# A change to a kernel

A Trainium2 kernel in raw Bass. Each change is traced through the code before it is run; then its result is given, and at the end why.

## The inputs

From the reference program:

~~~python
kernel_name = 'mk_perceiver_d2_seqx_r8_da69f1'
~~~

The reference program's inputs, by name, type and shape:

~~~text
x: float32 [2, 128, 128]
ctx_1024: float32 [2, 2048, 128]
mask_Bx1xSxS2_ff0: float32 [2, 1, 128, 2048]
L0_xattn_wq: float32 [128, 16, 8]
L0_xattn_wk: float32 [128, 16, 8]
L0_xattn_wv: float32 [128, 16, 8]
L0_xattn_wo: float32 [16, 8, 128]
L0_attn_W_dq: float32 [64, 128]
L0_attn_W_uq: float32 [128, 64]
L0_attn_W_dkv: float32 [64, 128]
L0_attn_W_uk: float32 [128, 64]
L0_attn_W_uv: float32 [128, 64]
L0_attn_W_o: float32 [128, 128]
L0_ffn_W: float32 [8, 128, 128]
L0_ffn_b: float32 [8, 128]
L0_ffn_logits: float32 [8]
L0_ffn_u: float32 [8]
L1_xattn_Wq: float32 [128, 128]
L1_xattn_Wk: float32 [128, 128]
L1_xattn_Wv: float32 [128, 128]
L1_xattn_Wo: float32 [128, 128]
L1_xattn_bo: float32 [128]
L1_attn_attn_w: float32 [384, 128]
L1_attn_attn_b: float32 [384]
L1_attn_out_w: float32 [128, 128]
L1_attn_out_b: float32 [128]
L1_ffn_router_weight: float32 [16, 128]
L1_ffn_e_bias: float32 [16]
L1_ffn_gate_w: float32 [16, 64, 128]
L1_ffn_up_w: float32 [16, 64, 128]
L1_ffn_down_w: float32 [16, 128, 64]
L1_ffn_sh_gate_w: float32 [128, 128]
L1_ffn_sh_up_w: float32 [128, 128]
L1_ffn_sh_down_w: float32 [128, 128]
~~~

## The kernel

This version passes the check below. Parts that the changes do not touch are left out, as marked.

~~~python
from contextlib import ExitStack
import numpy as np
import concourse.bass as bass
from concourse import mybir
F32 = mybir.dt.float32
BF16 = mybir.dt.bfloat16
U16 = mybir.dt.uint16
U32 = mybir.dt.uint32
I32 = mybir.dt.int32
ALU = mybir.AluOpType
ACT = mybir.ActivationFunctionType
AX = mybir.AxisListType
P = 128
B = 2
H = 16
HD = P // H
SK = 2048
NP = H // 2
NN = NP * B
KB = SK // P
PARTS = 3
# ... lines 22 to 32 stand in the diff
FB = E * 64 // P
FB1 = FB + 1
# ... lines 35 to 40 left out
PK_A = dict(x=0, wk0=256, ident=384, wq0=512, wv0=640, wo0=768)
PK_A1_W = 512
# ... lines 43 to 50 stand in the diff
PK_R_W = 544
# ... lines 52 to 62 stand in the diff
            return ctx.enter_context(nc.sbuf_tensor(name, shape, dt))
        sems = {}
        def S(name):
            if name not in sems:
                sems[name] = ctx.enter_context(nc.semaphore(name))
            return sems[name]
        bank = ctx.enter_context(nc.psum_tensor("bank", [P, 8, 512], F32))
        kscr = nc.dram_tensor("k_scratch", (2, B, PARTS, H, HD, SK), BF16, kind="Internal").ap()
# ... lines 71 to 75 left out
        ctxT_s = sb("ctxT_s", [P, B * SK])
        mask_s = sb("mask_s", [P, B, SK])
# ... lines 78 to 84 stand in the diff
        kpair = [sb(f"kpair{i}", [P, SK], BF16) for i in range(U)]
        q_rows = sb("q_rows", [P, NP, B * P], BF16)
# ... lines 87 to 91 left out
        m_rows = [sb(f"m_rows{i}", [P, P], BF16) for i in range(2)]
# ... lines 93 to 108 left out
        kexp = dead_v[:, 0:B * 4 * P].rearrange("p (b j k) -> p b j k", b=B, j=4)
        qexp = dead_v[:, B * 4 * P + B * H * VP:2 * B * 4 * P + B * H * VP].rearrange("p (b g q) -> p b g q", b=B, g=4)
# ... lines 111 to 123 stand in the diff
        att = sb("att", [P, B, P])
        attT = sb("attT", [P, B * P])
# ... lines 126 to 131 left out
        gum = sb("gum", [1, 64])
        gidx = sb("gidx", [1, 8], U32)
        wsel = sb("wsel", [P, P])
        bsel = sb("bsel", [P, P])
        biases = sb("biases", [P, 3, P])
        flag_f = sb("flag_f", [P, 3])
        flag_i = sb("flag_i", [1, 1], I32)
        ones_sq = sb("ones_sq", [P, P])
# ... lines 140 to 163 left out
        def B_(k, w=P):
            return wB[:, PK_B[k]:PK_B[k] + w]
# ... lines 166 to 169 left out
        ident = A_("ident")
        ones_row = R_("ones")
        sel_o = B_("sel_o", 18)
        WK = [A_("wk0"), B_("wk1")]
        WV = [A_("wv0"), B_("wv1")]
        WQ = [A_("wq0"), B_("wq1")]
# ... lines 176 to 187 stand in the diff
            sp.dma_start(wA[:, 0:PK_A1_W], packA[:, 0:PK_A1_W]).then_inc(S("in_A"), 16)
            sp.dma_start(ctxT_s[:, 0:1024], ctxT[:, 0:1024]).then_inc(S("in_ctx0"), 16)
# ... lines 190 to 200 stand in the diff
                for kp in range(PARTS):
                    sp.dma_start(kscr[l, b, kp, :, :, t:t + SK // 2],
# ... lines 203 to 229 stand in the diff
                cross_k(0, 6 + half)
            sp.dma_start(biases[:, :, :].rearrange("p k d -> p (k d)"),
                         packR[0:1, PK_R["bo1"]:PK_R["bo1"] + 3 * P].to_broadcast([P, 3 * P])).then_inc(S("in_bias"), 16)
            sp.dma_start(wC[:, :], packC).then_inc(S("in_C"), 16)
            for n in range(8, NN):
# ... lines 235 to 241 stand in the diff
            sp.dma_start(bsel[:, :], ffnb[bass.ds(idx, 1), :].to_broadcast([P, P])).then_inc(S("in_sel"), 16)
            for half in range(2):
# ... lines 244 to 251 left out
            sp.wait_ge(S("y_ready"), 2)
            sp.dma_start(out.rearrange("b t d -> t b d"), x).then_inc(S("out_done"), 16)
            sp.wait_ge(S("out_done"), 16)
# ... lines 255 to 261 stand in the diff
            def norm(ph):
                pool.wait_ge(S(f"{ph}_var"), 1)
# ... lines 264 to 269 left out
            def split_k(l, i):
# ... lines 271 to 274 left out
                if l and i == 0:
                    pool.wait_ge(S("k_stored1"), 16 * 2 * PARTS)
                pool.tensor_copy(kparts[:, 0, cols], s_sb[:, i, :]).then_inc(S("k_pool"), 1)
# ... lines 278 to 285 left out
            def cross(l):
                g0 = NN * l
                for n in range(NN):
# ... lines 289 to 294 left out
                    pool.wait_ge(S("m_high"), g + 1)
                    pool.tensor_tensor(m3[:, :, HR + 1], negm[n % 2][:, :], m3[:, :, HR], ALU.subtract) \
# ... lines 297 to 308 stand in the diff
            pool.tensor_copy(ident_b[:, :], ident).then_inc(S("idents"), 1)
            for c in range(4):
                prep_k(0, c)
            pool.wait_ge(S("m_zero"), 2)
# ... lines 313 to 328 stand in the diff
                pool.wait_ge(S("f_weight"), f // 2 + 1)
                pool.tensor_tensor(f_h[:, f, :], f_h[:, f, :], f_c[:, f, :], ALU.mult).then_inc(S("f_scaled"), 1)
        @block.scalar
        def _(act):
            act.dma_start(wR[:, :], packR).then_inc(S("in_R"), 16)
            chain = [0]
            def link(ins):
                chain[0] += 1
                ins.then_inc(S("act_link"), 1)
                act.wait_ge(S("act_link"), chain[0])
            def copy(dst, src, scale=1.0):
                return act.activation(dst, src, ACT.Copy, scale=scale)
            def prep_k(l, c):
                act.wait_ge(S("k_proj"), 4 * l + c + 1)
                if l and c == 0:
                    act.wait_ge(S("k_stored0"), 16 * 2 * PARTS)
                copy(kparts[:, 0, c * 512:(c + 1) * 512], bank[:, k_bank(l, c), :]).then_inc(S("k_high"), 1)
            def stage_k(l, i):
                act.wait_ge(S("k_ramp"), 4 * l + i + 1)
                copy(s_sb[:, i, :], bank[:, RAMP_BANK[i], :]).then_inc(S("k_staged"), 1)
            def prep_v(l, c):
                act.wait_ge(S("v_proj"), 4 * l + c + 1)
                copy(v_all[l][:, 0, c * 4:c * 4 + 4, :, 0:HD],
                     bank[:, v_bank(l, c), :].rearrange("p (k h d) -> p k h d", k=4, h=H)).then_inc(S("v_copied"), 1)
            def side_v(l, i):
                act.wait_ge(S("v_side"), 8 * l + i + 1)
                copy(v_all[l][:, 1, 2 * i:2 * i + 2, :, 0:HD],
                     bank[:, 6, 256:512].rearrange("p (k h d) -> p k h d", k=2, h=H)).then_inc(S("v_sided"), 1)
            def norm(ph):
                act.wait_ge(S(f"{ph}_xnTp"), 1)
                copy(xnT[:, :], bank[:, 0, 0:256]).then_inc(S(f"{ph}_xnT"), 1)
            def query(l):
                act.wait_ge(S("q_proj"), l + 1)
                copy(q_parts[:, 0, :], bank[:, 1, 0:256], SCALE).then_inc(S("q_high"), 1)
            def cross(l):
# ... lines 364 to 368 left out
                def put_qe(n):
                    act.wait_ge(S("qe_rows"), g0 + n + 1)
                    copy(q_exp[n % 2][:, :], bank[:, 6, 0:P]).then_inc(S("qe_put"), 1)
                def take_o(n):
                    act.wait_ge(S("pv_done"), 4 * (g0 + n + 1))
                    copy(o_sb[n % 2][:, :], bank[:, 7, 0:P]).then_inc(S("o_taken"), 1)
                def exp_unit(n, j):
                    act.wait_ge(S("b_done"), 8 * (g0 + n) + j + 1)
                    if j % 2 == 0 and 4 * (g0 + n) + j // 2 >= 2:
                        act.wait_ge(S("pv_done"), 4 * (g0 + n) + j // 2 - 1)
                    act.activation(probs[:, j % 4, :], bank[:, 4 + j % 2, :], ACT.Exp).then_inc(S("exp_done"), 1)
# ... lines 380 to 385 stand in the diff
                for n in range(NN):
                    for j in range(8):
                        exp_unit(n, j)
                        if j == 1 and n:
# ... lines 390 to 396 stand in the diff
                take_o(NN - 1)
                act.wait_ge(S("oT_p"), l + 1)
                copy(oT[:, :], bank[:, 0, 0:256]).then_inc(S("oT"), 1)
            def self_attention(l):
                wide_q = bank[:, 1, 0:256].rearrange("p (b q) -> p b q", b=B)
                wide_k = bank[:, 2, 0:256].rearrange("p (b k) -> p b k", b=B)
                act.wait_ge(S("k_self"), l + 1)
                if l:
                    act.activation(k_s[:, :, :], wide_k, ACT.Identity, bias=B_("bk", 1)).then_inc(S("k_s"), 1)
                    act.wait_ge(S("bq_s"), 1)
                    act.activation(q_s[:, :, :], wide_q, ACT.Identity, bias=bq_s[:, :], scale=SCALE).then_inc(S("q_s"), 1)
                else:
                    copy(k_s[:, :, :], wide_k).then_inc(S("k_s"), 1)
                    copy(q_s[:, :, :], wide_q, SCALE).then_inc(S("q_s"), 1)
                act.wait_ge(S("v_self"), l + 1)
# ... lines 412 to 442 stand in the diff
            act.wait_ge(S("in_R"), 16)
            link(act.activation(gum[:, 0:8], R_("u", 8), ACT.Ln))
# ... lines 445 to 452 stand in the diff
            prep_k(0, 3)
# ... lines 454 to 464 stand in the diff
            norm("n1")
            self_attention(0)
# ... lines 467 to 476 left out
            act.activation(r_e[:, :, :], bank[:, 1, 0:2 * E].rearrange("p (b e) -> p b e", b=B),
                           ACT.Exp, scale=-1.0).then_inc(S("r_exp"), 1)
# ... lines 479 to 485 left out
            copy(combT[:, :], bank[0:PARTS * E, 2, 0:256]).then_inc(S("combT"), 1)
# ... lines 487 to 493 left out
        def _(dve):
            chain = [0]
            def link(ins):
                chain[0] += 1
                ins.then_inc(S("dve_link"), 1)
                dve.wait_ge(S("dve_link"), chain[0])
            V = nc.vector
            for i in range(2):
                V.memset(m_rows[i][:, :], 0.0).then_inc(S("m_zero"), 1)
                V.memset(v_all[i][:, :, :, :, HD:VW], 1.0).then_inc(S("v_zero"), 1)
# ... lines 504 to 519 left out
            def norm(ph, before=None, after=None):
# ... lines 521 to 526 left out
                V.tensor_scalar(ve[:, :], mv[:, :, 1], EPS, None, ALU.add).then_inc(S(f"{ph}_var"), 1)
# ... lines 528 to 533 left out
                for b in range(B):
                    V.tensor_scalar(xn[:, b, :], x[:, b, :], mv[:, b, 0:1], rstd[:, b:b + 1],
                                    ALU.subtract, ALU.mult).then_inc(S(f"{ph}_xn"), 1)
# ... lines 537 to 546 left out
            def query(l):
                dve.wait_ge(S("q_high"), l + 1)
                link(V.scalar_tensor_tensor(q_rest[:, :], bank[:, 1, 0:256], SCALE, q_parts[:, 0, :],
                                            ALU.mult, ALU.subtract))
# ... lines 551 to 556 stand in the diff
                    dve.wait_ge(S("q_placed"), l + 1)
                    V.tensor_copy(q_rows[:, 2 * k:2 * k + 2, :],
# ... lines 559 to 563 left out
                def negate(n):
                    dve.wait_ge(S("max_done"), 4 * (g0 + n + 1))
                    if g0 + n >= 2:
                        dve.wait_ge(S("m_rows"), g0 + n - 1)
                    V.tensor_reduce(negm[n % 2][:, :], mx[n % 2][:, :, :].rearrange("p w a -> p a w"), AX.X, ALU.max,
                                    negate=True).then_inc(S("neg_done"), 1)
                def divide():
                    dve.wait_ge(S("o_heads"), g0 + NN)
                    for b in range(B):
                        V.reciprocal(o_rec[:, b, :], heads_ps(b)[:, :, HD]).then_inc(S("o_rec"), 1)
# ... lines 574 to 586 left out
                for n in range(NN):
# ... lines 588 to 590 left out
                    elif l == 0:
                        prep_k(1, 1)
# ... lines 593 to 598 stand in the diff
                    elif l == 0:
                        prep_k(1, 0 if n + 1 < NN else 3)
# ... lines 601 to 607 left out
            def self_attention(l, within=None):
                heads4 = B_("hsel", 4).unsqueeze(2).to_broadcast([P, 4, P])
                def expand_k(b):
# ... lines 611 to 646 stand in the diff
                    if l:
                        link(V.tensor_tensor(o_fill[:, b, :, :], o_fill[:, b, :, :], o[:, :, 0:VW], ALU.add))
                        o = o_fill[:, b, :, :]
                    link(V.reciprocal(s_rec[:, b, :], o[:, :, HD]))
# ... lines 651 to 664 stand in the diff
                    finish(b)
# ... lines 666 to 676 left out
            def gum_sum():
                dve.wait_ge(S("gum_exp"), 1)
                V.tensor_reduce(gum[:, 32:33], gum[:, 24:32], AX.X, ALU.add).then_inc(S("gum_sum"), 1)
            dve.wait_ge(S("in_A"), 16)
            norm("n0", gum_sum)
# ... lines 682 to 700 stand in the diff
                link(V.tensor_tensor(x[:, :, :], x[:, :, :], bias.unsqueeze(1).to_broadcast([P, B, P]), ALU.add))
# ... lines 702 to 714 left out
            add_bias(biases[:, 0, :], lambda: dve.wait_ge(S("in_bias"), 16))
            cross(1)
            V.tensor_scalar(bq_s[:, :], B_("bq", 1), SCALE, None, ALU.mult).then_inc(S("bq_s"), 1)
# ... lines 718 to 762 left out
            for f in range(FB1 + 1):
                if f < FB1:
# ... lines 765 to 767 left out
                    V.scalar_tensor_tensor(f_a[:, f % 2, :], f_t[:, f, :], 1.0, bank[:, 3 + f % 4, 0:256],
                                           ALU.add, ALU.mult).then_inc(S("f_silu"), 1)
# ... lines 770 to 778 left out
        def _(pe):
            T = nc.tensor
            def mm(out_, lhsT, rhs, start=True, stop=True, **kw):
                return T.matmul(out_, lhsT=lhsT, rhs=rhs, start=start, stop=stop, **kw)
# ... lines 783 to 823 left out
            def cross(l, masked):
# ... lines 825 to 837 left out
                def a_head(n, w, a):
                    rows, keys = slice(a * HOFF, (a + 1) * HOFF), slice(w * 512, (w + 1) * 512)
# ... lines 840 to 845 left out
                def b_unit(n, j):
                    k, a = j // 2, j % 2
                    rows = slice(a * HOFF, (a + 1) * HOFF)
# ... lines 849 to 861 left out
                def pv_group(n, k):
# ... lines 863 to 867 left out
                    for t in range(4):
                        for a in range(2):
                            row = (2 * a + t % 2) * 32
# ... lines 871 to 890 left out
                for n in range(NN):
                    for k in range(4):
# ... lines 893 to 907 left out
                        if l == 0 and (n, k) in k1_at:
                            if n + 1 < NN:
                                pe.wait_ge(S("max_done"), 4 * NN)
# ... lines 911 to 917 left out
            def cross_out(l):
                pe.wait_ge(S("o_div"), B * (l + 1))
                pe.wait_ge(S("max_done"), 4 * NN * (l + 1))
# ... lines 921 to 925 left out
                if l == 0:
# ... lines 927 to 930 left out
                    mm(bank[0:64, 4, 2 * P:3 * P], B_("w_uv", 64), B_("w_oT")).then_inc(S("fold1"), 1)
# ... lines 932 to 935 left out
                if l == 0:
                    pe.wait_ge(S("fold1_c"), 1)
                    mm(bank[:, 5, 0:P], C_("w_dkv"), v_eff[:, :])
                    mm(bank[0:64, 5, P:2 * P], B_("w_uk", 64), w_gT[:, :]).then_inc(S("fold2"), 1)
            def self_attention(l):
                wq, wk, wv = (B_("aq"), B_("ak"), B_("av")) if l else (w_g[:, :], wk_eff[:, :], wv_eff[:, :])
                mm(bank[:, 1, 0:256], wq, xnT[:, :]).then_inc(S("q_self"), 1)
                if l == 0:
                    pe.wait_ge(S("fold3_c"), 1)
                mm(bank[:, 2, 0:256], wk, xnT[:, :]).then_inc(S("k_self"), 1)
                if l == 0:
                    pe.wait_ge(S("k_rest1"), 4 + 4)
                for b in range(B):
                    last = mm(bank[:, 3, b * P:(b + 1) * P], xnT[:, b * P:(b + 1) * P], wv)
# ... lines 950 to 1035 stand in the diff
                        last = T.transpose(bank[:, 3, b * P:(b + 1) * P], att[:, b, :], ident)
                    last.then_inc(S("attT_p"), 1)
                    pe.wait_ge(S("attT"), 1)
# ... lines 1039 to 1044 stand in the diff
            transpose_xn("n0")
            prep_k(0, 3)
# ... lines 1047 to 1057 left out
            mm(bank[0:1, 7, 0:1], flag_f[:, 2:3], ones_col, start=False).then_inc(S("flag_sum"), 1)
            pe.wait_ge(S("flag"), 1)
            pe.wait_ge(S("m_zero"), 2)
# ... lines 1061 to 1071 left out
            mm(bank[:, 4, 0:P], C_("w_dkv"), k_effT[:, :]).then_inc(S("fold3"), 1)
# ... lines 1073 to 1090 left out
            self_attention(1)
            norm("n5")
# ... lines 1093 to 1099 stand in the diff
                o = bank[:, 3 + f % 4, :]
                for k, c in (("gate", 0), ("up", 256)):
# ... lines 1102 to 1135 left out
def constants():
# ... lines 1137 to 1145 stand in the diff
            sel_o[t * 32 + c, t // 2, c] = 1.0
    hsel = np.zeros((P, 4), np.float32)
    qsel = np.zeros((P, 4), np.float32)
    for h in range(H):
        hsel[h * HD:(h + 1) * HD, h % 4] = 1.0
        qsel[h * HD:(h + 1) * HD, h // 4] = SCALE
    rep = np.zeros((PARTS, E, FB * P), np.uint16)
# ... lines 1153 to 1173 stand in the diff
                            f["L0_xattn_wv"].reshape(P, P), f["L0_xattn_wo"].reshape(P, P)], axis=1)
    aw = f["L1_attn_attn_w"].reshape(H, 3, HD, P)
    ab = f["L1_attn_attn_b"].reshape(H, 3, HD)
    aq, ak, av = (aw[:, i].reshape(P, P).T for i in range(3))
    bq, bk, bv = (ab[:, i].reshape(P) for i in range(3))
# ... lines 1179 to 1185 stand in the diff
    down = np.concatenate([f["L1_ffn_down_w"].transpose(0, 2, 1).reshape(E * 64, P), f["L1_ffn_sh_down_w"].T], axis=0)
    packM = np.concatenate([f["L1_ffn_gate_w"].reshape(E * 64, P).T, f["L1_ffn_sh_gate_w"].T,
                            f["L1_ffn_up_w"].reshape(E * 64, P).T, f["L1_ffn_sh_up_w"].T,
                            down.reshape(FB1, P, P).transpose(1, 0, 2).reshape(P, FB1 * P)], axis=1)
    ctxT = f["ctx_1024"].reshape(B * SK, P).T
    ins = dict(packA=packA, packB=packB, packC=packC, packR=packR, packM=packM, ffnW=f["L0_ffn_W"], ffnb=f["L0_ffn_b"],
               mask=f["mask_Bx1xSxS2_ff0"], ctxT=ctxT, selq_d=selq, rep_d=rep, cm_d=cm)
# ... lines 1193 to 1202 left out
~~~

## The check

Each version is built for the chip and then run in the instruction-level simulator with its race detector on. The run must end, and the outputs must be finite and agree with the reference within bounds. A version can fail by a data race, a semaphore race, a deadlock, NaN or inf, wrong values, a read of memory that it has not written, or a refusal by the build. The simulator fills memory that was never written with NaN and refuses most reads of bytes that still belong to an earlier tile. The race detector takes semaphore waits and drains, with what follows from them, as order. Queue order serves between TensorE's matmuls and transposes, except in the row-tile case below; on another engine it does not order a compute instruction's write after an earlier compute instruction's read, whatever the distance. It also counts as data races, when nothing orders them, two engines on one PSUM bank and 32-partition quadrant, reads included; two matmuls from different row tiles of one tiling mode into one bank and quadrant; and two Pool instructions in which different Q7 cores both read or both write the same 16 partitions, the cores being counted from each operand's start partition. A wait on an engine's compute instruction covers its earlier compute instructions. Most reads of SBUF or PSUM bytes last written under another tensor's name are refused, padding included.

## Change 1, to the kernel above

~~~diff
--- before.py
+++ after.py
@@ -22,11 +22,13 @@
 SLOTS = [(0, 0), (0, 1), (0, 2), (1, 0), (1, 1), (2, 0)]
 K_TIMES = [sum(kp == part for kp, _ in SLOTS) for part in range(PARTS)]
 K_LOADS = 2 * PARTS
+K_BASE = [sum(K_TIMES[:part]) * HD for part in range(PARTS)]
 HR = len(SLOTS) * HD
 HOFF = 64
 VW = HD + 1
 VP = 32
 Q_BANK = (0, 1, 4, 5)
+WARM = 36
 RAMP_BANK = (4, 5, 7, 4)
 U = 4
 E = 16
@@ -43,8 +45,8 @@
 PK_A_W = 896
 PK_B = dict(wk1=0, wv1=128, wq1=256, wo1=384, w_oT=512, w_uv=640, w_uk=704, aq=768, ak=896, av=1024,
             aoT=1152, router=1280, hsel=1296, qsel=1300, sel_o=1304, bq=1322, bk=1323,
-            rsel=1324, fill=1328, nfill=1329, upper=1330)
-PK_B_W = 1458
+            fill=1324, nfill=1325, upper=1326)
+PK_B_W = 1454
 PK_C = dict(w_dq=0, w_uqT=128, w_dkv=256)
 PK_C_W = 384
 PK_R = dict(u=0, logits=8, bo1=16, bv=144, bout=272, ebias=400, ones=416)
@@ -52,11 +54,10 @@
 PK_M = dict(gate=0, up=1152, down=2304)
 PK_M_W = 3456
 K1_BANK = (0, 1, 2, 3)
-A_BANK = (4, 5, 6, 7)
-T_BANK = ((0, 1, 2, 3), (4, 1, 2, 3))
-NEG_BANK = (4, 5)
-PV_BANK = (0, 6)
-BACK_BANK = (7, 5)
+S_BANK = ((4, 5, 6, 7), (0, 1, 2, 3))
+PV_BANK = (4, 0)
+BACK_BANK = (5, 1)
+SUF_BANK = 6
 def perceiver_kernel(nc, packA, packB, packC, packR, packM, ffnW, ffnb, mask, ctxT, selq_d, rep_d, cm_d, out):
     with ExitStack() as ctx:
         def sb(name, shape, dt=F32):
@@ -78,7 +79,7 @@
         selq = sb("selq", [P, 2 * PARTS * P], BF16)
         rep = sb("rep", [PARTS * E, FB * P], BF16)
         ident_b = sb("ident_b", [P, P], BF16)
-        cm = sb("cm", [P, 2, P], BF16)
+        cm = sb("cm", [P, P], BF16)
         kparts = sb("kparts", [P, PARTS, B * SK], BF16)
         k_rest = [sb(f"k_rest{i}", [P, 512]) for i in range(4)]
         v_all = [sb(f"v_all{l}", [P, B, KB, H, VW]) for l in range(2)]
@@ -111,13 +112,12 @@
         v32 = dead_v[:, B * 4 * P:B * 4 * P + B * H * VP].rearrange("p (b h w) -> p b h w", b=B, h=H)
         s_sb = sb("s_sb", [P, 2 * 4, 512])
         wide = mask_s[:, :, :].rearrange("p b (w n) -> p (b w) n", n=512)
-        o_flat = sb("o_flat", [P, B, 512])
+        o_flat = wide[:, 4:6, :]
         q_s = sb("q_s", [P, B, P])
         k_s = sb("k_s", [P, B, P])
         bq_s = sb("bq_s", [P, 1])
-        s_neg = sb("s_neg", [P, B, P])
-        s_row = sb("s_row", [P, B, 4, P])
-        suf = sb("suf", [P, B, H, VW])
+        s_neg = sb("s_neg", [P, B, 4 * (P + 1)])
+        s_row = wide[:, 6:8, :].rearrange("p b (j q) -> p b j q", j=4)
         e_fill = sb("e_fill", [P, B, H])
         o_fill = sb("o_fill", [P, B, H, VW])
         s_rec = sb("s_rec", [P, B, H])
@@ -176,12 +176,22 @@
         WO = [A_("wo0"), B_("wo1")]
         def heads_ps(b):
             return bank[:, 7 - b, 256:256 + H * 9].rearrange("p (h c) -> p h c", c=9)
+        def s_max_of(b):
+            v = s_neg[:, b, :].rearrange("p (j r) -> p j r", j=4)[:, :, 0:P]
+            return v.rearrange("p j (g r) -> p g j r", r=32)[:, :, :, 0]
         def r_bank(k):
             return 2 if k % 2 else 7
         def k_bank(l, c):
             return K1_BANK[c] if l else 4 + c
         def v_bank(l, c):
             return 7 - c % 2 if l else 2 + c % 2
+        def load_head(eng, l, p, b, u, a):
+            for kp in range(PARTS):
+                times = K_TIMES[kp]
+                row = a * HOFF + K_BASE[kp]
+                src = kscr[l, b, kp, p * 2 + a:p * 2 + a + 1, :, :].rearrange("h d t -> (h d) t")
+                src = src.unsqueeze(1).to_broadcast([HD, times, SK])
+                eng.dma_start(kpair[u][row:row + times * HD, :], src).then_inc(S(f"k_loaded{u}"), 16)
         block = ctx.enter_context(nc.Block())
         @block.sync
         def _(sp):
@@ -190,11 +200,11 @@
             sp.dma_start(wA[:, PK_A1_W:PK_A_W], packA[:, PK_A1_W:PK_A_W]).then_inc(S("in_A2"), 16)
             sp.dma_start(ctxT_s[:, 1024:2048], ctxT[:, 1024:2048]).then_inc(S("in_ctx1"), 16)
             sp.dma_start(selq[:, :].bitcast(U16), selq_d).then_inc(S("in_selq"), 16)
-            for b in range(B):
-                sp.dma_start(mask_s[:, b, :], mask[b, 0, :, :]).then_inc(S(f"in_mask{b}"), 16)
             for c in range(2, 4):
                 sp.dma_start(ctxT_s[:, c * 1024:(c + 1) * 1024], ctxT[:, c * 1024:(c + 1) * 1024]) \
                     .then_inc(S(f"in_ctx{c}"), 16)
+            for b in range(B):
+                sp.dma_start(mask_s[:, b, :], mask[b, 0, :, :]).then_inc(S(f"in_mask{b}"), 16)
             def store_k(l, b, half):
                 sp.wait_ge(S("k_low"), 8 * l + 4 * b + 2 * half + 2)
                 t = half * SK // 2
@@ -203,27 +213,22 @@
                                  kparts[:, kp, b * SK + t:b * SK + t + SK // 2]).then_inc(S(f"k_stored{b}"), 16)
             def load_k(l, p, b, u):
                 for a in range(2):
-                    row = a * HOFF
-                    for kp in range(PARTS):
-                        times = K_TIMES[kp]
-                        src = kscr[l, b, kp, p * 2 + a:p * 2 + a + 1, :, :].rearrange("h d t -> (h d) t")
-                        src = src.unsqueeze(0).to_broadcast([times, HD, SK])
-                        sp.dma_start(kpair[u][row:row + times * HD, :], src).then_inc(S(f"k_loaded{u}"), 16)
-                        row += times * HD
+                    load_head(sp, l, p, b, u, a)
             def cross_k(l, n):
                 if n % NP == 0:
                     sp.wait_ge(S(f"k_stored{n // NP}"), 16 * 2 * PARTS * (l + 1))
                 if l or n >= U:
                     sp.wait_ge(S("b_done"), 8 * (NN * l + n - U + 1))
-                elif n == 0:
-                    sp.wait_ge(S("k_ones"), U)
                 load_k(l, n % NP, n // NP, n % U)
             for half in range(2):
                 store_k(0, 0, half)
-            for n in range(2):
+            sp.wait_ge(S("k_stored0"), 16 * 2 * PARTS)
+            sp.wait_ge(S("k_ones"), U)
+            load_head(sp, 0, 0, 0, 0, 0)
+            for n in range(1, 3):
                 cross_k(0, n)
             sp.dma_start(wB[:, :], packB).then_inc(S("in_B"), 16)
-            for n in range(2, 6):
+            for n in range(3, 6):
                 cross_k(0, n)
             for half in range(2):
                 store_k(0, 1, half)
@@ -235,7 +240,7 @@
                 cross_k(0, n)
             sp.dma_start(wM[:, :], packM).then_inc(S("in_M"), 16)
             sp.dma_start(rep[:, :].bitcast(U16), rep_d).then_inc(S("in_M"), 16)
-            sp.dma_start(cm[:, :, :].rearrange("p t k -> p (t k)").bitcast(U16), cm_d).then_inc(S("in_cm"), 16)
+            sp.dma_start(cm[:, :].bitcast(U16), cm_d).then_inc(S("in_M"), 16)
             sp.wait_ge(S("idx"), 1)
             idx = sp.value_load(gidx[0:1, 0:1], min_val=0, max_val=7)
             sp.dma_start(wsel[:, :], ffnW[bass.ds(idx, 1), :, :]).then_inc(S("in_sel"), 16)
@@ -255,7 +260,6 @@
         @block.gpsimd
         def _(pool):
             pool.memset(mhalf[:, :], -0.5).then_inc(S("mhalf"), 1)
-            pool.memset(s_neg[:, :, :], 0.0).then_inc(S("neg_zero"), 1)
             two_ones = float(np.array([0x3F80, 0x3F80], np.uint16).view(np.float32)[0])
             for i in range(U):
                 pool.memset(kpair[i][:, :].bitcast(F32), two_ones).then_inc(S("k_ones"), 1)
@@ -297,12 +301,23 @@
                         .then_inc(S("m_rows"), 1)
                     if n < 4:
                         split_k(l, n)
-            def bias_v():
-                pool.wait_ge(S("v32"), 2)
-                pool.wait_ge(S("in_bias"), 16)
-                v = v32[:, :, :, 0:HD]
-                bias = biases[:, 1, :].rearrange("p (h d) -> p h d", h=H).unsqueeze(1)
-                pool.tensor_tensor(v, v, bias.to_broadcast([P, B, H, HD]), ALU.add).then_inc(S("v_biased"), 1)
+            def self_attention(l):
+                if l:
+                    pool.wait_ge(S("v32"), 2)
+                    pool.wait_ge(S("in_bias"), 16)
+                    v = v32[:, :, :, 0:HD]
+                    bias = biases[:, 1, :].rearrange("p (h d) -> p h d", h=H).unsqueeze(1)
+                    pool.tensor_tensor(v, v, bias.to_broadcast([P, B, H, HD]), ALU.add).then_inc(S("v_biased"), 1)
+                pool.wait_ge(S("q_s"), l + 1)
+                for b in range(B):
+                    pool.tensor_tensor(qexp[:, b, :, :], q_s[:, b, :].unsqueeze(1).to_broadcast([P, 4, P]),
+                                       B_("hsel", 4).unsqueeze(2).to_broadcast([P, 4, P]), ALU.mult) \
+                        .then_inc(S("qexp"), 1)
+                for w in range(8):
+                    pool.wait_ge(S("s_exp"), 8 * l + w + 1)
+                    v = s_sb[:, w, :].rearrange("p (j q) -> p j q", j=4)
+                    pool.affine_select(out=v, in_=v, compare_op=ALU.is_ge, fill=0.0, base=0, pattern=[[0, 4], [1, P]],
+                                       channel_multiplier=-1).then_inc(S("s_cut"), 1)
             pool.wait_ge(S("mhalf"), 1)
             norm("n0")
             pool.wait_ge(S("in_A"), 16)
@@ -313,16 +328,18 @@
             cross(0)
             for c in range(4):
                 prep_k(1, c)
+            pool.memset(s_neg[:, :, :], 0.0).then_inc(S("neg_zero"), 1)
             pool.wait_ge(S("pv_done"), 4 * NN)
             pool.memset(v32, 0.0).then_inc(S("v32_zero"), 1)
             pool.wait_ge(S("v32_zero"), 1)
             pool.memset(v32[:, :, :, HD:HD + 1], 1.0).then_inc(S("v32_ones"), 1)
             norm("n1")
+            self_attention(0)
             norm("n2")
             norm("n3")
             cross(1)
             norm("n4")
-            bias_v()
+            self_attention(1)
             norm("n5")
             for f in range(FB):
                 pool.wait_ge(S("f_inner"), f + 1)
@@ -380,6 +397,11 @@
                 k1_after = {(14, 7): 0, (15, 2): 1, (15, 4): 2, (15, 6): 3}
                 for k in range(2):
                     put_rows(k)
+                if l == 0:
+                    act.wait_ge(S("gum_sum"), 1)
+                    act.activation(gum[:, 33:34], gum[:, 32:33], ACT.Ln).then_inc(S("gum_lse"), 1)
+                    act.wait_ge(S("gum_lse"), 1)
+                    act.activation(gum[:, 62:63], gum[:, 33:34], ACT.Exp, scale=-1.0)
                 for i in range(4):
                     stage_k(l, i)
                 put_qe(0)
@@ -390,7 +412,7 @@
                             take_o(n - 1)
                         if j == 3 and n < NP:
                             side_v(l, n)
-                        if j == 6 and n + 1 < NN:
+                        if j == 5 and n + 1 < NN:
                             put_qe(n + 1)
                         if l == 0 and (n, j) in k1_after:
                             prep_k(1, k1_after[n, j])
@@ -412,31 +434,29 @@
                 act.wait_ge(S("v32_ones"), 1)
                 copy(v32[:, :, :, 0:HD], bank[:, 3, 0:256].rearrange("p (b h d) -> p b h d", b=B, d=HD)) \
                     .then_inc(S("v32"), 1)
-                if l:
-                    act.wait_ge(S("suf_done"), 1)
-                    copy(suf[:, :, :, :], bank[:, 0, 0:B * H * VW].rearrange("p (b h c) -> p b h c", b=B, c=VW)) \
-                        .then_inc(S("suf"), 1)
                 def exp_fill(b):
                     act.wait_ge(S("s_neg"), 2 * l + b + 1)
                     act.activation(e_fill[:, b, :].rearrange("p (g j) -> p g j", g=4),
-                                   s_neg[:, b, :].rearrange("p (g r) -> p g r", g=4)[:, :, 0:4], ACT.Exp,
+                                   s_max_of(b), ACT.Exp,
                                    bias=B_("fill", 1)).then_inc(S("e_fill"), 1)
                 def exp_group(b, g):
                     act.wait_ge(S("st_done"), 8 * l + 4 * b + g + 1)
-                    act.activation(s_sb[:, 4 * b + g, :], bank[:, T_BANK[b][g], :], ACT.Exp).then_inc(S("s_exp"), 1)
+                    act.activation(s_sb[:, 4 * b + g, :], bank[:, S_BANK[b][g], :], ACT.Exp).then_inc(S("s_exp"), 1)
                 def flat(b):
                     act.wait_ge(S("pv_self"), 8 * l + 4 * b + 4)
                     copy(o_flat[:, b, :], bank[:, PV_BANK[b], :]).then_inc(S("o_flat"), 1)
+                act.wait_ge(S("neg_t"), 2 * l + 1)
+                copy(s_row[:, 0, :, :].rearrange("p j q -> p (j q)"), bank[:, S_BANK[0][3], :]).then_inc(S("s_row"), 1)
                 if l:
                     exp_fill(0)
                 for g in range(4):
                     exp_group(0, g)
-                flat(0)
                 if l:
                     exp_fill(1)
                 for g in range(4):
                     exp_group(1, g)
-                flat(1)
+                for b in range(B):
+                    flat(b)
                 if l:
                     act.wait_ge(S("attT_p"), 1)
                     copy(attT[:, :], bank[:, 3, 0:256]).then_inc(S("attT"), 1)
@@ -445,8 +465,6 @@
             act.activation(gum[:, 8:16], gum[:, 0:8], ACT.Ln, scale=-1.0).then_inc(S("gum_ln"), 1)
             act.wait_ge(S("gum_shift"), 1)
             act.activation(gum[:, 24:32], gum[:, 16:24], ACT.Exp).then_inc(S("gum_exp"), 1)
-            act.wait_ge(S("gum_sum"), 1)
-            act.activation(gum[:, 33:34], gum[:, 32:33], ACT.Ln).then_inc(S("gum_lse"), 1)
             for c in range(3):
                 prep_k(0, c)
             norm("n0")
@@ -454,11 +472,12 @@
             query(0)
             for c in range(4):
                 prep_v(0, c)
-            act.wait_ge(S("gum_lse"), 1)
-            act.activation(gum[:, 62:63], gum[:, 33:34], ACT.Exp, scale=-1.0)
             act.wait_ge(S("in_mask1"), 16)
             act.activation(s_sb[:, 0:4, :].rearrange("p w n -> p (w n)"), mask_s[:, 1, :], ACT.Abs,
                            accum_out=flag_f[:, 1:2]).then_inc(S("mask1_sum"), 1)
+            act.wait_ge(S("k_stored0"), 16 * 2 * PARTS)
+            act.wait_ge(S("k_ones"), U)
+            load_head(act, 0, 0, 0, 0, 1)
             cross(0)
             for c in range(2):
                 prep_v(1, c)
@@ -551,6 +570,13 @@
                 link(V.tensor_copy(q_parts[:, 1, :], q_rest[:, :]))
                 V.tensor_tensor(q_parts[:, 2, :], q_rest[:, :], q_parts[:, 1, :], ALU.subtract) \
                     .then_inc(S("q_split"), 1)
+            def choose():
+                dve.wait_ge(S("gum_lse"), 1)
+                link(V.tensor_scalar(gum[:, 36:44], gum[:, 16:24], gum[:, 33:34], None, ALU.subtract))
+                dve.wait_ge(S("gum_ln"), 1)
+                link(V.tensor_tensor(gum[:, 44:52], gum[:, 36:44], gum[:, 8:16], ALU.subtract))
+                link(V.max(gum[:, 52:60], gum[:, 44:52]))
+                V.max_index(gidx[:, :], gum[:, 52:60], gum[:, 44:52]).then_inc(S("idx"), 1)
             def cross(l):
                 g0 = NN * l
                 def put_rows(k):
@@ -593,6 +619,8 @@
                         prep_k(1, 2)
                     if n + 1 < NN:
                         negate(n + 1)
+                    if l == 0 and n == 2:
+                        choose()
                     if n + 2 < NN:
                         maxima(n + 2, 0)
                         maxima(n + 2, 1)
@@ -611,36 +639,26 @@
                     dve.wait_ge(S("k_s"), l + 1)
                     V.tensor_tensor(kexp[:, b, :, :], k_s[:, b, :].unsqueeze(1).to_broadcast([P, 4, P]), heads4,
                                     ALU.mult).then_inc(S("kexp"), 1)
-                def expand_q(b):
-                    dve.wait_ge(S("q_s"), l + 1)
-                    V.tensor_tensor(qexp[:, b, :, :], q_s[:, b, :].unsqueeze(1).to_broadcast([P, 4, P]), heads4,
-                                    ALU.mult).then_inc(S("qexp"), 1)
                 def s_max(b):
                     dve.wait_ge(S("sa_done"), 2 * l + b + 1)
-                    neg = s_neg[:, b, :].rearrange("p (g r) -> p g r", g=4)[:, :, 0:4]
+                    neg = s_max_of(b)
                     if l == 0 and b == 0:
                         dve.wait_ge(S("neg_zero"), 1)
                     for i in range(2):
                         last = V.tensor_reduce(neg[:, 2 * i:2 * i + 2, :],
-                                               bank[:, 4 + 2 * i:6 + 2 * i, :].rearrange("p g (j k) -> p g j k", j=4),
+                                               bank[:, S_BANK[b][2 * i]:S_BANK[b][2 * i] + 2, :].rearrange("p g (j k) -> p g j k", j=4),
                                                AX.X, ALU.max, negate=True)
                     if l:
                         link(last)
                         last = V.tensor_scalar(neg, neg, B_("nfill", 1), None, ALU.min)
                     last.then_inc(S("s_neg"), 1)
-                def rows(b):
-                    dve.wait_ge(S("neg_t"), 2 * l + b + 1)
-                    if l:
-                        dve.wait_ge(S("st_done"), 4 * b + 4)
-                    V.tensor_tensor(s_row[:, b, :, :],
-                                    bank[:, NEG_BANK[b], 0:P].unsqueeze(1).to_broadcast([P, 4, P]),
-                                    B_("rsel", 4).unsqueeze(2).to_broadcast([P, 4, P]), ALU.mult) \
-                        .then_inc(S("s_row"), 1)
                 def finish(b):
                     if l:
                         dve.wait_ge(S("suf"), 1)
                         dve.wait_ge(S("e_fill"), b + 1)
-                        link(V.tensor_tensor(o_fill[:, b, :, :], suf[:, b, :, :],
+                        w = H * VW
+                        suf = bank[:, SUF_BANK, b * w:(b + 1) * w].rearrange("p (h c) -> p h c", c=VW)
+                        link(V.tensor_tensor(o_fill[:, b, :, :], suf,
                                              e_fill[:, b, :].unsqueeze(2).to_broadcast([P, H, VW]), ALU.mult))
                     dve.wait_ge(S("o_back"), 2 * l + b + 1)
                     o = bank[:, BACK_BANK[b], :].rearrange("p (h w) -> p h w", w=VP)
@@ -651,14 +669,12 @@
                     V.tensor_tensor(att[:, b, :].rearrange("p (h d) -> p h d", h=H), o[:, :, 0:HD],
                                     s_rec[:, b, :].unsqueeze(2).to_broadcast([P, H, HD]), ALU.mult) \
                         .then_inc(S("att"), 1)
-                expand_k(0)
-                expand_q(0)
-                expand_k(1)
-                s_max(0)
-                expand_q(1)
-                rows(0)
-                s_max(1)
-                rows(1)
+                for b in range(B):
+                    expand_k(b)
+                for b in range(B):
+                    s_max(b)
+                dve.wait_ge(S("neg_t"), 2 * l + 2)
+                V.tensor_copy(s_row[:, 1, :, :].rearrange("p j q -> p (j q)"), bank[:, S_BANK[1][3], :]).then_inc(S("s_row"), 1)
                 if within:
                     within()
                 for b in range(B):
@@ -682,19 +698,13 @@
             for c in range(4):
                 prep_k(0, c)
             query(0)
-            dve.wait_ge(S("gum_lse"), 1)
-            link(V.tensor_scalar(gum[:, 36:44], gum[:, 16:24], gum[:, 33:34], None, ALU.subtract))
             dve.wait_ge(S("in_mask0"), 16)
             V.tensor_scalar(s_sb[:, 4:8, :].rearrange("p w n -> p (w n)"), mask_s[:, 0, :], 0.0, None, ALU.not_equal,
                             ALU.add, accum_out=flag_f[:, 0:1])
             dve.wait_ge(S("mask1_sum"), 1)
             V.tensor_scalar(flag_f[:, 2:3], flag_f[:, 1:2], 0.0, None, ALU.not_equal).then_inc(S("flag_rows"), 1)
-            dve.wait_ge(S("gum_ln"), 1)
-            link(V.tensor_tensor(gum[:, 44:52], gum[:, 36:44], gum[:, 8:16], ALU.subtract))
             dve.wait_ge(S("flag_sum"), 1)
             V.tensor_copy(flag_i[:, :], bank[0:1, 7, 0:1]).then_inc(S("flag"), 1)
-            link(V.max(gum[:, 52:60], gum[:, 44:52]))
-            V.max_index(gidx[:, :], gum[:, 52:60], gum[:, 44:52]).then_inc(S("idx"), 1)
             cross(0)
             def add_bias(bias, ready):
                 ready()
@@ -950,86 +960,71 @@
                 last.then_inc(S("v_self"), 1)
                 if l == 0:
                     pe.wait_ge(S("v_copied"), 6)
-                    pe.wait_ge(S("in_cm"), 16)
+                    pe.wait_ge(S("in_M"), 48)
                 def group(g):
                     return slice(32 * g, 32 * g + 32)
-                def mask(o, t):
-                    mm(o, ident_b[:, :], cm[:, t, :].unsqueeze(1).to_broadcast([P, 4, P]), stop=False)
                 def scores(b):
+                    if b:
+                        pe.wait_ge(S("q_s"), l + 1)
+                        pe.wait_ge(S("v32"), l + 1)
                     for g in range(4):
-                        if b and g == 0:
-                            pe.wait_ge(S("s_row"), 2 * l + 1)
-                        mask(bank[:, A_BANK[g], :].rearrange("p (j k) -> p j k", j=4), 0)
+                        mm(bank[:, S_BANK[b][g], :].rearrange("p (j k) -> p j k", j=4), ident_b[:, :],
+                           cm[:, :].unsqueeze(1).to_broadcast([P, 4, P]), stop=False)
                     pe.wait_ge(S("q_s"), l + 1)
                     pe.wait_ge(S("kexp"), 2 * l + b + 1)
                     for g in range(4):
-                        last = mm(bank[:, A_BANK[g], :], q_s[group(g), b, :],
+                        last = mm(bank[:, S_BANK[b][g], :], q_s[group(g), b, :],
                                   kexp[group(g), b, :, :].rearrange("p j k -> p (j k)"), start=False)
                     last.then_inc(S("sa_done"), 1)
+                def neg_rows(b):
+                    pe.wait_ge(S("s_neg"), 2 * l + b + 1)
+                    for j in range(4):
+                        last = T.transpose(bank[:, S_BANK[b][3], j * P:(j + 1) * P],
+                                           s_neg[:, b, j * P:(j + 1) * P], ident)
+                    last.then_inc(S("neg_t"), 1)
                 def turned(b):
-                    if b == 0:
-                        pe.wait_ge(S("kexp"), 2 * l + 2)
-                        pe.wait_ge(S("v32"), l + 1)
-                        if l:
-                            pe.wait_ge(S("suf"), 1)
-                    else:
-                        pe.wait_ge(S("s_neg"), 2 * l + 2)
-                        pe.wait_ge(S("s_exp"), 8 * l + 4)
                     pe.wait_ge(S("k_s"), l + 1)
-                    for g in range(4):
-                        mask(bank[:, T_BANK[b][g], :].rearrange("p (j k) -> p j k", j=4), 1)
                     pe.wait_ge(S("qexp"), 2 * l + b + 1)
                     for g in range(4):
-                        mm(bank[:, T_BANK[b][g], :], k_s[group(g), b, :],
-                           qexp[group(g), b, :, :].rearrange("p j q -> p (j q)"), start=False, stop=False)
-                def neg_rows(b):
-                    pe.wait_ge(S("s_neg"), 2 * l + b + 1)
-                    T.transpose(bank[:, NEG_BANK[b], 0:P], s_neg[:, b, :], ident).then_inc(S("neg_t"), 1)
+                        if g == 3:
+                            pe.wait_ge(S("s_row"), 2 * l + b + 1)
+                        mm(bank[:, S_BANK[b][g], :], k_s[group(g), b, :],
+                           qexp[group(g), b, :, :].rearrange("p j q -> p (j q)"), stop=False)
                 def subtract(b):
-                    pe.wait_ge(S("s_row"), 2 * l + b + 1)
                     for g in range(4):
-                        mm(bank[:, T_BANK[b][g], :], ones_sq[group(g), :],
-                           s_row[group(g), b, :, :].rearrange("p j q -> p (j q)"), start=False) \
-                            .then_inc(S("st_done"), 1)
+                        mm(bank[:, S_BANK[b][g], :], ones_sq[group(g), :],
+                           s_row[group(g), b, :, :].rearrange("p j q -> p (j q)"), start=False)                             .then_inc(S("st_done"), 1)
                 def values(b, g):
                     if g == 0 and b == 0:
                         pe.wait_ge(S("v_biased"), 1) if l else pe.wait_ge(S("v32"), 1)
-                    pe.wait_ge(S("s_exp"), 8 * l + 4 * b + g + 1)
+                    pe.wait_ge(S("s_cut"), 8 * l + 4 * b + g + 1)
                     for t in range(4):
                         last = mm(bank[t * 32:(t + 1) * 32, PV_BANK[b], g * P:(g + 1) * P], v32[:, b, 4 * g + t, :],
                                   s_sb[:, 4 * b + g, t * P:(t + 1) * P])
                     last.then_inc(S("pv_self"), 1)
                 def back(b):
                     pe.wait_ge(S("o_flat"), 2 * l + b + 1)
-                    if b == 0:
-                        pe.wait_ge(S("s_neg"), 2 * l + 2)
-                    else:
-                        pe.wait_ge(S("s_row"), 2 * l + 2)
                     for g in range(4):
                         last = T.transpose(bank[:, BACK_BANK[b], g * P:(g + 1) * P], o_flat[:, b, g * P:(g + 1) * P], ident)
                     last.then_inc(S("o_back"), 1)
-                scores(0)
+                for b in range(B):
+                    scores(b)
+                for b in range(B):
+                    neg_rows(b)
+                    turned(b)
+                    subtract(b)
+                for g in range(4):
+                    values(0, g)
                 if l:
-                    pe.wait_ge(S("v_biased"), 1)
+                    w = H * VW
                     for b in range(B):
-                        last = mm(bank[:, 0, b * H * VW:(b + 1) * H * VW].rearrange("p (h c) -> p h c", c=VW),
+                        last = mm(bank[:, SUF_BANK, b * w:(b + 1) * w].rearrange("p (h c) -> p h c", c=VW),
                                   B_("upper"), v32[:, b, :, 0:VW])
-                    last.then_inc(S("suf_done"), 1)
-                turned(0)
-                neg_rows(0)
-                scores(1)
-                subtract(0)
-                values(0, 0)
-                values(0, 1)
-                values(0, 2)
-                neg_rows(1)
-                turned(1)
-                values(0, 3)
-                subtract(1)
-                back(0)
+                    last.then_inc(S("suf"), 1)
                 for g in range(4):
                     values(1, g)
-                back(1)
+                for b in range(B):
+                    back(b)
                 if l:
                     pe.wait_ge(S("att"), 4)
                     for b in range(B):
@@ -1039,6 +1034,9 @@
                     for b in range(B):
                         last = mm(bank[:, 4, b * P:(b + 1) * P], attT[:, b * P:(b + 1) * P], B_("aoT"))
                     last.then_inc(S("att_out"), 1)
+            pe.wait_ge(S("m_zero"), 2)
+            for i in range(WARM):
+                mm(bank[:, 7, 0:P], m_rows[i % 2][:, :], m_rows[i % 2][:, :])
             pe.wait_ge(S("in_A"), 16)
             for c in range(3):
                 prep_k(0, c)
@@ -1093,7 +1091,7 @@
             for b in range(B):
                 mm(bank[:, 1, b * E:(b + 1) * E], xnT[:, b * P:(b + 1) * P], B_("router", E))
             mm(bank[:, 1, 64:64 + E], ones_row, R_("ebias", E)).then_inc(S("r_logits"), 1)
-            pe.wait_ge(S("in_M"), 32)
+            pe.wait_ge(S("in_M"), 48)
             def inner(f):
                 if f >= 4:
                     pe.wait_ge(S("f_inner"), f - 3)
@@ -1137,9 +1135,9 @@
     one = np.uint16(0x3F80)
     selq = np.zeros((P, 2, PARTS, P), np.uint16)
     for h in range(H):
-        for s, (_, qp) in enumerate(SLOTS):
+        for kp, qp in SLOTS:
             for d in range(HD):
-                selq[h * HD + d, h // 2 % 2, qp, (h % 2) * HOFF + s * HD + d] = one
+                selq[h * HD + d, h // 2 % 2, qp, (h % 2) * HOFF + K_BASE[kp] + d * K_TIMES[kp] + qp] = one
     sel_o = np.zeros((P, 2, 9), np.float32)
     for t in range(4):
         for c in range(VW):
@@ -1153,21 +1151,17 @@
     for e in range(E):
         rep[:, e, e * 64:(e + 1) * 64] = one
     rep = rep.reshape(PARTS * E, FB * P)
-    rsel = np.zeros((P, 4), np.float32)
-    for g in range(4):
-        for j in range(4):
-            rsel[32 * g + j, j] = 1.0
     fill = np.full((P, 1), -10000.0, np.float32)
     fill[P - 1] = -BIG
     later = np.arange(P)[:, None] < np.arange(P)[None, :]
     low = np.uint16(np.float32(-BIG).view(np.uint32) >> 16)
-    cm = np.stack([np.where(later, low, np.uint16(0)), np.where(later.T, low, np.uint16(0))], axis=1).astype(np.uint16)
-    return cm.reshape(P, 2 * P), rsel, fill, later.T.astype(np.float32), selq.reshape(P, 2 * PARTS * P), sel_o.reshape(P, 18), hsel, qsel, rep
+    cm = np.where(later, low, np.uint16(0)).astype(np.uint16)
+    return cm, fill, later.T.astype(np.float32), selq.reshape(P, 2 * PARTS * P), sel_o.reshape(P, 18), hsel, qsel, rep
 def kernel(**inp):
     import concourse.bacc as bacc
     from concourse.bass_utils import run_bass_kernel_spmd
     f = {k: np.ascontiguousarray(v) for k, v in inp.items()}
-    cm, rsel, fill, upper, selq, sel_o, hsel, qsel, rep = constants()
+    cm, fill, upper, selq, sel_o, hsel, qsel, rep = constants()
     x = f["x"]
     ident = np.eye(P, dtype=np.float32)
     packA = np.concatenate([x[0], x[1], f["L0_xattn_wk"].reshape(P, P), ident, f["L0_xattn_wq"].reshape(P, P),
@@ -1179,7 +1173,7 @@
     packB = np.concatenate([f["L1_xattn_Wk"].T, f["L1_xattn_Wv"].T, f["L1_xattn_Wq"].T, f["L1_xattn_Wo"].T,
                             f["L0_attn_W_o"].T, f["L0_attn_W_uv"], f["L0_attn_W_uk"], aq, ak, av,
                             f["L1_attn_out_w"].T, f["L1_ffn_router_weight"].T, hsel, qsel, sel_o,
-                            bq[:, None], bk[:, None], rsel, fill, -fill, upper], axis=1)
+                            bq[:, None], bk[:, None], fill, -fill, upper], axis=1)
     packC = np.concatenate([f["L0_attn_W_dq"], f["L0_attn_W_uq"].T, f["L0_attn_W_dkv"]], axis=1)
     packR = np.concatenate([f["L0_ffn_u"], f["L0_ffn_logits"], f["L1_xattn_bo"], bv, f["L1_attn_out_b"],
                             f["L1_ffn_e_bias"], np.ones(P, np.float32)])[None, :]
~~~

### Trace

1. Hunks in diff order.
 - Constants: `K_BASE`, `WARM`, `PK_B` offsets, `S_BANK`, `PV_BANK`, `BACK_BANK`, `SUF_BANK`.
 - `cm` becomes [P, P]. `o_flat` and `s_row` become views of `mask_s`. `s_neg` grows to 4·129 columns, and `suf` leaves SBUF for bank 6.
 - `load_head` interleaves the K copies. Unit 0, head a=1 is loaded from the scalar queue.
 - Sync: the mask load moves after ctx, and `cm` counts on `in_M`.
 - Pool: `s_neg` memset moves; `qexp` and `affine_select` (`s_cut`) are new.
 - Scalar: gumbel tail and `put_qe` move; `s_row` 0 is copied here.
 - Vector: `choose`, `s_max`, `s_row` 1.
 - Tensor: self attention is reordered and the warm matmuls are added.
 - Host: `selq`, `cm`, `packB`.

2. Do the interleaved K rows still meet the right Q rows? `K_TIMES` is 3, 2, 1, so `K_BASE` is 0, 24, 40 and HR stays 48. The source [8, times, SK] puts copy r of dimension d at `row + d*times + r`. `selq` uses `K_BASE[kp] + d * K_TIMES[kp] + qp`, and in `SLOTS` the qp values for each kp run 0..times-1. For kp=1, d=7, qp=1 this is 24+14+1=39, the last row before 40. They match.

3. Unit 0 is loaded from two queues. Sync and scalar each add 3·16 to `k_loaded0`, 96 in all, as before. Each first waits for `k_stored0` at 96 and `k_ones` at U, so the DRAM read and the overwrite of the memset are ordered. The scalar wait needs `k_low` at 4, which comes from the `prep_k(0, c)` work already issued on each engine. Sync does not wait on scalar's load before storing. The next user of `kpair[0]`, n=4, waits `b_done` ≥ 8. This is closed.

4. Warm matmuls read `m_rows` after `m_zero` reaches 2, so the data are zeros. They write bank 7 with start on. The later writer, `prep_k(0, 3)` at bank 4+3, is on the same engine. The first refill of `m_rows` in `cross` follows `max_done` or later PE signals. No unwritten byte is read.

5. Gumbel tail: scalar waits `gum_sum` inside `cross(0)`, raises `gum_lse`, then waits on it before the second activation. Vector's `choose` runs at n == 2, while scalar reaches `gum_lse` before its first exp unit. Sync waits `idx` only after its layer 0 K loads and `in_M`, so no cycle appears.

6. `put_qe(n + 1)` moves from j == 6 to j == 5. Could the PE need exp 6 before producing those rows? The PE lines that issue them are left out, so this cannot be closed from the print. The PE consumers of exp 6 are naturally the last PV group or the next unit's bank 4, so a cycle would require the rows to be issued behind one of these.

7. `in_M` totals wM, rep and cm: 48. Both printed PE waits are 48. `packB`: bk ends at 1324, fill 1324, nfill 1325, upper 1326, width 1454. These agree with the concatenation.

8. `s_neg`. Element (j, g) sits at 129j + 32g. Block j of the transpose starts at 128j, so the element is column 32g + j there. The nearest foreign element for block j is 129(j-1)+96 = 129j-33, below 128j for j ≤ 3; the next one above is 129(j+1), past the block. Hence row 32g+j of block j holds the negated max and the rest are zeros. `ones_sq[group(g), :]` sums exactly that row. The zeros come from Pool's memset, and vector waits `neg_zero` before the first write. The tensor's last transposed column is 511 of 516.

9. Self attention banks, l=0. `scores(0)` writes banks 4..7 behind the same `v_copied` and `k_rest1` waits as before. `scores(1)` writes 0..3, whose readers on scalar (banks 1, 2 for q_s, k_s; 3 for v32) are covered by `q_s` and `v32`. Each g uses its own bank, so row tiles do not meet in one bank; the full-height mask matmul is another tiling mode.

10. `neg_rows(b)` waits `s_neg`, which follows both reductions reading all four banks. `turned` starts the banks fresh and for g == 3 waits `s_row` before overwriting bank 7 or 3. Can vector's increment meet the first wait on `s_row`? Vector waits `neg_t` ≥ 2, and `neg_rows(1)` is issued after `turned(0)` has passed its wait. So only scalar can meet it. The deadlock question closes the same way: scalar needs only `neg_t` 1.

11. `s_row` and `o_flat` overlay `mask_s`. The writers wait `neg_t` or `pv_self`, after the PE's layer-0 mask reads and the flag reads. The name is still `mask_s`. Whether layer 1's cross attention reads the mask is in omitted lines.

12. Pool `qexp`: it waits `q_s`, and the PE's packB use precedes `k_self`, so the hsel read follows transitively. For l=1, `q_s` at 2 also follows the PE's old `qexp` reads. The overlay on `v_all[0]` is safe after `pv_done`, waited before the v32 memset.

13. `affine_select` keeps q - p ≥ 0 with partition p the key: causal. It is in SBUF, in place, behind `s_exp`. Is inf possible before the cut? Only if a future score exceeds the allowed max by about 88; with normalised activations that seems unlikely, though it is data dependent. `values` waits `s_cut` 8l+4b+g+1, up to 16 for l=1.

14. PV bank 4 for b=0 was read by exp group 0, covered by `s_cut` 1; bank 0 by `s_cut` 5. Bank 6 for the suffix is written after `values(0, 3)`, so exp group 2 is done reading. Vector reads it after `suf`, while PE uses 0, 5, 1. `back` writes 5 and 1 behind `o_flat`, issued after all exps. `flat(1)` reads 0 while 5 is written. Layer 1's 3 and 4 follow `att` at 4. The suffix is 288 columns.

15. Space falls: `o_flat`, `s_row`, `suf` and half of `cm` leave, more than the 3104 bytes that `s_neg` gains.

16. The riskiest accesses are the reused banks after exp, closed by `pe.wait_ge(S("s_cut"), 8 * l + 4 * b + g + 1)`. The remaining doubts are the omitted `put_qe` partner, whether layer 1's cross attention reads the mask, and overflow before the cut. The forecast is a pass.

Verdict before the run: it passes the check (chance of passing: 80 in 100).

### Result

The version produced NaN or inf.

~~~text
NonfiniteError: dt.float32@bank_set+3584:[[4096, 128], [1, 512]]_acted has 2 nonfinite elements, 0.0030517578125%
~~~

## Trying a fix

Step 13 named the overflow. Offset 3584 is 7·512, bank 7, `S_BANK[0][3]`, which `exp_group(0, 3)` reads as [128, 512]; 2 of 65536 elements are 0.00305%. The diff dropped mask 1, so `s_cut` comes too late. Future keys need the mask before `ACT.Exp`, in both batches.

~~~diff
--- before.py
+++ after.py
@@ -989,6 +989,8 @@
                         if g == 3:
                             pe.wait_ge(S("s_row"), 2 * l + b + 1)
+                        mm(bank[:, S_BANK[b][g], :].rearrange("p (j q) -> p j q", j=4), cm[:, :],
+                           ident_b[:, :].unsqueeze(1).to_broadcast([P, 4, P]), stop=False)
                         mm(bank[:, S_BANK[b][g], :], k_s[group(g), b, :],
-                           qexp[group(g), b, :, :].rearrange("p j q -> p (j q)"), stop=False)
+                           qexp[group(g), b, :, :].rearrange("p j q -> p (j q)"), start=False, stop=False)
                 def subtract(b):
                     for g in range(4):
~~~

With `cm` stationary and `ident_b` moving, the product is the transpose of `cm`: low exactly where the key lies after the query. Those exponentials become 0, and the cut leaves them 0. The mask for g == 3 stays behind the `s_row` wait; no semaphore count or space changes. The full-height matmul before a row tile repeats the pattern of `scores`. A second fault hidden by the early stop is the main risk. Chance of passing: 80 in 100.

The patched version passed the check.

The pass confirms that masking before `ACT.Exp` closes the fault; the patched version was not run on a chip. The patch cures it: `cm` as the stationary operand supplies the turned mask for both batches. It gives up part of the change, the missing second mask product in `turned`. The `affine_select` is kept, though the mask now does its work.

## Why change 1 failed

The deciding rule is the check's own, that a version fails by "NaN or inf", joined to fp32 arithmetic: exp overflows above about 88.7, and an activation's result counts even if a later instruction overwrites it. `s_max` covers permitted keys only, so subtracting it bounds nothing for a later key. Before the change, the low values that `mask` with selector 1 added in `turned` protected the exponential.

On a chip the cut may discard the infs before `values`, so harm there is unclear (not run).

The trace in hindsight. Step 13 stood at the fault and closed it wrongly. It asked whether inf is possible before the cut, then answered with "normalised activations that seems unlikely". No printed line bounds q·k: normalised input passes through folded weights and `SCALE`, and no printed line limits their product.

The diff itself showed what to weigh. It took the selector 1 mask out of `turned`, while `s_max` still excluded future keys. The size of the overflow depends on inputs that are not printed, but the lost bound is in the code. Step 16 listed overflow as a remaining doubt, and the verdict still gave 80.

The other counts recheck: 3104 bytes for `s_neg`, `K_BASE` 0, 24, 40, and column 32g + j. The doubt about `put_qe` was no fault: the patched version keeps j == 5 and passes.

To carry over. When a change moves a softmax mask from before the exponential to after it, check whether the subtracted maximum still covers the masked entries. If it does not and nothing printed bounds those scores, count overflow at the exponential as a failure of this check even though a later select discards it.
